# Causal attention with lookahead keys and a top-3 mixture-of-experts layer

A Trainium2 kernel in raw Bass, and a series of changes to it. Each change is traced through the code, then its result is given.

The kernel handles eight batches of 512 tokens, with eight attention heads per batch followed by fifteen routed experts and one shared expert. Each engine has its own instruction stream: SP moves data, the PE does matmuls and transposes, ScalarE and VectorE evacuate PSUM and do softmax, norms and routing, and GpSimd does SBUF-only elementwise work. Many fp32 operands are split into a high and a low part, so that three matmuls stand in for one. Heads 0 to 5 of the first batch run before a hardware loop; each trip then finishes one batch's attention, starts the next batch and interleaves the finished batch's experts with the next batch's heads. The eight PSUM banks are shared among many uses, and counted semaphores order every handover.

## The inputs

The reference program's inputs, by name, type and shape:

~~~text
L0_attn_x: float32 [8, 512, 128]
L0_attn_w_qkv: float32 [128, 6144]
L0_attn_w_out: float32 [1024, 128]
L0_ffn_router_W: float32 [128, 15]
L0_ffn_router_b: float32 [15]
L0_ffn_sW1: float32 [128, 128]
L0_ffn_sb1: float32 [128]
L0_ffn_sW2: float32 [128, 128]
L0_ffn_sb2: float32 [128]
L0_ffn_eW1: float32 [15, 128, 128]
L0_ffn_eb1: float32 [15, 128]
L0_ffn_eW2: float32 [15, 128, 128]
L0_ffn_eb2: float32 [15, 128]
~~~

## The kernel

This version passes the check below. Parts that the changes do not touch are left out, as marked.

~~~python
import concourse.bass as bass
from concourse import mybir
from contextlib import ExitStack
P = 128
B, S, D = 8, 512, 128
H = 8
NT = S // P
E = 15
EA = E + 1
TOPK = 3
SCALE = float(D) ** -0.5
EPS = 1e-5
MASKED = -1e30
BIG = 3e38
F32 = mybir.dt.float32
F32R = mybir.dt.float32r
FFN_HEAD = 4
LOOP_HEAD = 6
P_GROUPS = [3], [2], [1, 0]
ROWS = [3, 2, 1, 0]
QKVS = dict(qu=0, ku=1, vu=2, q=3, k=4, v=5)
def castle_moe(nc, x, w_qkv, w_out, router_w, router_b, s_w1, s_b1, s_w2, s_b2, e_w1, e_b1, e_w2, e_b2, out):
    ALU, ACT, AX = mybir.AluOpType, mybir.ActivationFunctionType, mybir.AxisListType
    ctx = ExitStack()
    with ctx:
        def sb(name, shape, dt=F32):
            return ctx.enter_context(nc.sbuf_tensor(name, shape, dt))
        def sem(name):
            return ctx.enter_context(nc.semaphore(name))
# ... lines 30 to 41 left out
        SILU_ROW = (NT - 1) * P
        SILU_SIZE = (NT - 1) * S + P
# ... lines 44 to 82 left out
        bank = [ctx.enter_context(nc.psum_tensor(f"bank{n}", [P, 512], F32)) for n in range(8)]
        b_att, b_q, b_u, b_la = bank[0], bank[1], bank[2], bank[3]
        b_rows, b_pt = bank[4:6], bank[6:8]
        VALUES_V = [1, 3, 8, 9, 10, 11, 12, 13]
        VALUES_A = [0, 2, 4, 5, 6, 7, 14, 15]
        VALUE_BANK = [5, 4, 7, 5, 4, 7, 5, 4, 7, 4, 5, 0, 1, 7, 6, 0]
        YE_BANK = [bank[6], bank[7], bank[3], bank[1]]
        CW_BEFORE, BIAS_BEFORE = 3, 5
        b_cw = bank[2]
        def value_bank(k):
            return bank[VALUE_BANK[k]]
# ... lines 94 to 102 left out
        for n in QKVS:
            s["w_" + n] = sem("w_" + n)
        def p_blocks(dst, src, rows):
            at = 0
            for i in rows:
# ... lines 108 to 110 left out
                       src[:, at:at + n * P].rearrange("p (j q) -> p j q", q=P))
                at += (i + 1) * P
        def p_bank(h, n):
            return (b_pt[0], b_pt[1], b_u if h >= H - 2 else b_q)[n]
        def normalise(dst, tiles, which=range(NT)):
            for t in which:
                last = nc.vector.tensor_scalar(dst[:, t, :], tiles[t], mv[:, t, 0:1], rstd[:, t:t + 1], ALU.subtract, ALU.mult)
            return last
# ... lines 119 to 123 left out
        xv = x.rearrange("b (t p) d -> b p t d", p=P)
        ov = out.rearrange("b (t p) d -> b p t d", p=P)
        order = ["qu", "ku", "q", "k", "v"]
        PRODUCT_BANK = [2, 3, 0, 6, 7, 1]
        products = [("mu", 0, 1), ("mq", 2, 3), ("wv", 4, None)]
        prod_dst = dict(mu=(mu_hi, mu_lo), mq=(mq_hi, mq_lo), wv=(wv_hi, wv_lo))
        @block.sync
        def _(sp):
            for n in order[0:2] + ["vu"] + order[2:]:
                if n == order[1]:
                    sp.dma_start(x_in[:, :, :], xv[0]).then_inc(s["x_loaded"], 16)
                sp.dma_start(w_raw[n], w_qkv[:, QKVS[n] * 1024:(QKVS[n] + 1) * 1024]).then_inc(s["w_" + n], 16)
            sp.dma_start(wo_raw[:, :, :], w_out.rearrange("(h p) n -> p h n", p=P)).then_inc(s["w_loaded"], 16)
            sp.dma_start(w1_raw[:, 0:E, :], e_w1.rearrange("e d n -> d e n")).then_inc(s["ffn_loaded"], 16)
            sp.dma_start(w1_raw[:, E, :], s_w1).then_inc(s["ffn_loaded"], 16)
            sp.dma_start(w2[:, 0:E, :], e_w2.rearrange("e d n -> d e n")).then_inc(s["ffn_loaded"], 16)
            sp.dma_start(w2[:, E, :], s_w2).then_inc(s["ffn_loaded"], 16)
            sp.dma_start(b1_raw[0:E, :], e_b1).then_inc(s["ffn_loaded"], 16)
            sp.dma_start(b1_raw[E:EA, :], s_b1.rearrange("(a n) -> a n", a=1)).then_inc(s["ffn_loaded"], 16)
            sp.dma_start(b2[0:E, :], e_b2).then_inc(s["ffn_loaded"], 16)
            sp.dma_start(b2[E:EA, :], s_b2.rearrange("(a n) -> a n", a=1)).then_inc(s["ffn_loaded"], 16)
            sp.dma_start(rw[:, :], router_w).then_inc(s["ffn_loaded"], 16)
            sp.dma_start(rb[:, :], router_b.partition_broadcast(P)).then_inc(s["stored"], 16)
            def load_x(b):
                sp.wait_ge(s["xn_ready"], b)
                sp.dma_start(x_in[:, :, :], xv[b]).then_inc(s["x_loaded"], 16)
            def load_residual(b):
                sp.wait_ge(s["x1_ready"], b)
                sp.dma_start(x_res[:, :, :], xv[b]).then_inc(s["res_loaded"], 16)
            def store(b):
                sp.wait_ge(s["result_ready"], b + 1)
                sp.dma_start(ov[b], result[:, :, :]).then_inc(s["stored"], 16)
            load_x(1)
            sp.dma_start(x_res[:, :, :], xv[0]).then_inc(s["res_loaded"], 16)
            with sp.Fori(0, B - 2) as b:
                load_x(b + 2)
                load_residual(b + 1)
                store(b)
            load_residual(B - 1)
            store(B - 2)
            store(B - 1)
            sp.wait_ge(s["stored"], 16 * (B + 1))
        @block.gpsimd
        def _(pool):
# ... lines 168 to 183 left out
            def inv_sqrt(n):
                pool.wait_ge(s["var_ready"], n)
                g.tensor_tensor(rstd[:, :], var_eps[:, :], half_power[:, :], ALU.pow).then_inc(s["rstd_ready"], 1)
            def whole(dst, hi, lo):
                return g.tensor_tensor(dst, hi.bitcast(F32), lo.bitcast(F32), ALU.add)
            def whole_x(n):
                pool.wait_ge(s["xlo_made"], n)
                whole(xn_t[:, :], xn_hi[:, :], xn_lo[:, :]).then_inc(s["xt_moved"], 1)
            def whole_y(b):
                pool.wait_ge(s["ylo_made"], b + 1)
                whole(y_t[:, :], y_hi[:, :], y_lo[:, :]).then_inc(s["yt_moved"], 1)
# ... lines 195 to 208 left out
            def head(b, h, masks=True, norm=None, routing=None):
                for n, i in enumerate(ROWS):
                    if n == 2 and routing is not None:
                        mask_ties(routing)
                    pool.reg_add(row_count, row_count, 1)
                    pool.wait_ge(s["consts_made"], 8)
                    pool.wait_ge(s["inv_made"], row_count)
                    g.tensor_scalar(probs[i], probs[i], row_inv[:, i:i + 1], 1.0,
                                    ALU.mult, ALU.mult).then_inc(s["row_normed"], 1)
                if norm is not None:
                    inv_sqrt(norm)
                if masks:
                    mask_silu(h + 1)
            def mask_ties(b):
                pool.wait_ge(s["ties_ready"], b + 1)
                pairs = [P, NT, E, E]
                g.tensor_tensor(tied[:, :, :, :], ties[:, :, :].unsqueeze(2).to_broadcast(pairs),
                                lower[:, :, :].unsqueeze(1).to_broadcast(pairs), ALU.mult).then_inc(s["ties_masked"], 1)
# ... lines 227 to 231 left out
            for h in range(LOOP_HEAD):
                head(0, h)
                if h < 2:
                    pool.wait_ge(s["w1_hi_made"], 1)
                    e = slice(h * EA // 2, (h + 1) * EA // 2)
                    g.tensor_tensor(w1_lo[:, e, :], w1_raw[:, e, :], w1_hi[:, e, :].bitcast(F32), ALU.subtract)\
                        .then_inc(s["w1_lo_made"], 1)
            with pool.Fori(0, B - 1) as b:
                for h in range(LOOP_HEAD, H):
# ... lines 241 to 252 left out
                head(B - 1, h, masks=h < H - 1)
            inv_sqrt(4 * B - 2)
            inv_sqrt(4 * B - 1)
            whole_y(B - 1)
            mask_ties(B - 1)
            inv_sqrt(4 * B)
        @block.tensor
        def _(pe):
            mm = nc.tensor.matmul
            def mm3(dst, a_hi, a_lo, c_hi, c_lo, start=True, stop=True, skip=False):
                mm(dst, a_lo, c_hi, start=start, stop=False, skip_group_check=skip)
                mm(dst, a_hi, c_lo, start=False, stop=False, skip_group_check=skip)
                return mm(dst, a_hi, c_hi, start=False, stop=stop, skip_group_check=skip)
            def tile(t):
                return slice(t * P, (t + 1) * P)
            def transpose_x():
                for t in range(NT):
                    last = nc.tensor.transpose(b_q[:, tile(t)], xn[:, t, :], ident[:, :])
                last.then_inc(s["xt_made"], 1)
            def value_group(k, b):
                before = [n for n in range(k) if VALUE_BANK[n] == VALUE_BANK[k]]
                if before:
                    wait_values(before[-1], b)
                elif VALUE_BANK[k] == 1:
                    pe.wait_ge(s["qlo_made"], H * b + 1)
                if k == 14:
                    pe.wait_ge(s["b1_moved"], 1)
                    if not isinstance(b, int):
                        pe.wait_ge(s["normed_made"], 2 * b - 1)
                hi, lo = ((wu_hi, wu_lo), (wv_hi, wv_lo))[k // 8]
                t, half = (k % 8) // 2, k % 2
                c = slice(half * 512, half * 512 + 512)
                mm3(value_bank(k)[:, :], xn_hi[:, tile(t)], xn_lo[:, tile(t)], hi[:, c], lo[:, c])\
                    .then_inc(s["val_made"], 1)
            def wait_values(k, b):
                if k in VALUES_V:
                    pe.wait_ge(s["val_moved_v"], len(VALUES_V) * b + VALUES_V.index(k) + 1)
                else:
                    pe.wait_ge(s["val_moved_a"], len(VALUES_A) * b + VALUES_A.index(k) + 1)
            def project_u(h):
                c = slice(h * D, (h + 1) * D)
                mm3(b_u[:, :], mu_hi[:, c], mu_lo[:, c], xn_hi[:, :], xn_lo[:, :]).then_inc(s["u_made"], 1)
            def project_q(h):
                c = slice(h * D, (h + 1) * D)
                mm3(b_q[:, :], mq_hi[:, c], mq_lo[:, c], xn_hi[:, :], xn_lo[:, :]).then_inc(s["q_made"], 1)
            def lookahead_logits(g1, first_of=None):
                pe.wait_ge(s["u_moved"], g1)
                if first_of is not None:
                    pe.wait_ge(s["xt_moved"], first_of + 1)
                if not isinstance(g1, int) or g1 > 1:
                    pe.wait_ge(s["silu_made"], g1 - 1)
                for t in range(NT):
                    last = mm(b_la[:, tile(t)], xn_t[:, tile(t)], qu_t[:, tile(t)], start=True, stop=True)
                last.then_inc(s["quku_made"], 1)
            def lookahead_sum(h, g1):
# ... lines 308 to 310 left out
                last.then_inc(s["su_made"], 1)
            def score_row(n):
                i = ROWS[n]
                w = (i + 1) * P
                mm3(b_rows[n % 2][:, 0:w], q_hi[:, tile(i)], q_lo[:, tile(i)], xn_hi[:, 0:w], xn_lo[:, 0:w])\
                    .then_inc(s["row_made"], 1)
            def transpose_rows(rows, dst, signal=True):
                at = 0
                for i in rows:
                    for j in range(i + 1):
                        last = nc.tensor.transpose(dst[:, at:at + P], probs[i][:, tile(j)], ident[:, :])
                        at += P
                last.then_inc(s["pt_made"], 1)
            def attend(h, j, first=False, end=False):
                c = slice(h * D, (h + 1) * D)
                if j == NT - 1:
                    return mm(b_att[:, j * P:S], vp_last[:, c], p_last[h % 2], start=first, stop=end, skip_group_check=True)
                at = slice(4 * j * P, (3 * j + NT) * P)
                return mm3(b_att[:, j * P:S], vp_hi[:, j, c], vp_lo[:, j, c], p_hi[h % 2][:, at], p_lo[h % 2][:, at],
                           start=first, stop=end, skip=True)
            def hidden_layer(e):
                mm3(b_rows[e % 2][:, :], w1_hi[:, e, :], w1_lo[:, e, :], y_hi[:, :], y_lo[:, :]).then_inc(s["hid_made"], 1)
            def output_layer(b, e):
                pe.wait_ge(s["hid_ready"], EA * b + e + 1)
                if e < 4 and not isinstance(b, int):
                    if e == 2:
                        pe.wait_ge(s["silu_made"], H * b + H + FFN_HEAD + 1)
                    else:
                        pe.wait_ge(s["pt_moved"], 3 * (H * b + H + FFN_HEAD) - {0: 2, 1: 1, 3: 0}[e])
                if e >= 4:
                    pe.wait_ge(s["ye_added"], EA * b + e - 3)
                for t in range(NT):
                    last = mm(YE_BANK[e % 4][:, tile(t)], hidden[e % 2][:, tile(t)], w2[:, e, :], start=True, stop=True)
                last.then_inc(s["ye_made"], 1)
            pe.wait_ge(s["consts_made"], 8)
            for k in range(10):
                m, half = k // 2, k % 2
                if half == 0:
                    pe.wait_ge(s["w_" + order[m]], 16)
                if k >= 4:
                    pe.wait_ge(s["wt_moved_a" if k % 2 == 0 else "wt_moved_v"], (k - 4) // 2 + 1)
                for n in range(4):
                    c = (half * 4 + n) * D
                    last = nc.tensor.transpose(bank[4 + k % 4][:, tile(n)], w_raw[order[m]][:, c:c + D], ident[:, :])
                last.then_inc(s["wt_made"], 1)
                if k == 3:
                    pe.wait_ge(s["xn_ready"], 1)
                    transpose_x()
            k = 0
            for name, left, right in products:
                moved = (left if right is None else right) + 1
                pe.wait_ge(s["wt_moved_a"], moved)
                pe.wait_ge(s["wt_moved_v"], moved)
                if right is None:
                    pe.wait_ge(s["w_loaded"], 16)
                    pe.wait_ge(s["xlo_made"], 1)
                for half in range(2):
                    for n in range(4):
                        h = half * 4 + n
# ... lines 370 to 372 left out
                    k += 1
            def head(b, h, finishing=None, finished=None):
                g0 = H * b + h
                pe.wait_ge(s["qlo_made"], g0 + 1)
                if h == 0:
                    wait_values(9, b)
                score_row(0)
                if h == 0:
                    wait_values(10, b)
                score_row(1)
                if finished is not None and h == FFN_HEAD:
                    pe.wait_ge(s["ye_added"], EA * finished + EA - 1)
                if h < H - 1:
                    lookahead_logits(g0 + 2)
                if h >= 2:
                    pe.wait_ge(s["pt_moved"], 3 * g0 - 1)
                    attend(h - 1, 2)
                    attend(h - 1, 3)
                if finishing is not None and h == 2:
                    router_logits(finishing)
                pe.wait_ge(s["row_maxed"], 4 * g0 + 1)
                score_row(2)
                pe.wait_ge(s["row_maxed"], 4 * g0 + 2)
# ... lines 396 to 400 left out
                    wait_values(15, b)
                if h:
                    pe.wait_ge(s["pt_moved"], 3 * g0)
                    attend(h - 1, 0, first=h == 1)
                if h == H - 1 and not isinstance(b, int):
                    pe.wait_ge(s["xn_ready"], b + 2)
                    transpose_x()
# ... lines 408 to 412 left out
                if finishing is not None and h == 2:
                    pe.wait_ge(s["logits_moved"], finishing + 1)
                pe.wait_ge(s["row_normed"], 4 * g0 + 1)
                if h == 0:
# ... lines 417 to 429 left out
                if finishing is not None and h == 1:
                    pe.wait_ge(s["ylo_made"], finishing + 1)
                    project_u(h + 2)
                if h < H - 2:
                    pe.wait_ge(s["qlo_made"], g0 + 2)
                pe.wait_ge(s["row_normed"], 4 * g0 + 4)
                transpose_rows(P_GROUPS[2], p_bank(h, 2))
            def transpose_x1n(b, dst):
                pe.wait_ge(s["x1n_ready"], b + 1)
                for t in range(NT):
                    last = nc.tensor.transpose(dst[:, tile(t)], x1n[:, t, :], ident[:, :])
                last.then_inc(s["yt_made"], 1)
            def router_logits(b):
                pe.wait_ge(s["yt_moved"], b + 1)
                for t in range(NT):
                    c = slice(t * 16, t * 16 + E)
                    last = mm(b_u[:, c], y_t[:, tile(t)], rw[:, :], start=True, stop=True)
                last.then_inc(s["logits_made"], 1)
            def transpose_gates(b):
                pe.wait_ge(s["cw_ready"], b + 1)
                if not isinstance(b, int):
                    pe.wait_ge(s["u_moved"], H * b + H + FFN_HEAD + 2)
                for t in range(NT):
                    last = nc.tensor.transpose(b_cw[0:EA, tile(t)], cw[:, t, :], ident[:, :])
                last.then_inc(s["cwt_made"], 1)
            def gated_biases(b):
                pe.wait_ge(s["cwt_moved"], b + 1)
                for t in range(NT):
                    last = mm(b_cw[:, tile(t)], cw_t[:, tile(t)], b2[:, :], start=True, stop=True)
                last.then_inc(s["bias_made"], 1)
            def experts(b):
                pe.wait_ge(s["w1_lo_made"], 2)
                pe.wait_ge(s["b1_moved"], 1)
                hidden_layer(0)
                hidden_layer(1)
                for e in range(EA):
                    if e == CW_BEFORE:
                        transpose_gates(b)
                    if e == BIAS_BEFORE:
                        gated_biases(b)
                    output_layer(b, e)
                    if e + 2 < EA:
                        hidden_layer(e + 2)
            def attend_last(b):
                pe.wait_ge(s["pt_moved"], 3 * (H * b + H) - 1)
                attend(H - 1, 2)
                attend(H - 1, 3)
                pe.wait_ge(s["pt_moved"], 3 * (H * b + H))
                attend(H - 1, 0)
                attend(H - 1, 1, end=True).then_inc(s["att_made"], 1)
            def attention_tokens(b):
                pe.wait_ge(s["att_moved"], b + 1)
                for t in range(NT):
                    last = nc.tensor.transpose(b_pt[0][:, tile(t)], att_t[:, tile(t)], ident[:, :])
                last.then_inc(s["atok_made"], 1)
            pe.wait_ge(s["splits_made"], 1)
            value_group(0, 0)
            value_group(1, 0)
            pe.wait_ge(s["prod_lo"], 6)
            for k in range(2, 8):
                value_group(k, 0)
            project_u(0)
            project_q(0)
# ... lines 493 to 501 left out
            pe.wait_ge(s["ffn_loaded"], 16 * 9)
            nc.tensor.transpose(b_pt[0][:, 0:EA], b1_raw[:, :], ident[0:EA, 0:EA]).then_inc(s["b1_made"], 1)
            for h in range(LOOP_HEAD):
                head(0, h)
            with pe.Fori(0, B - 1) as b:
                for h in range(LOOP_HEAD, H):
                    head(b, h)
                pe.wait_ge(s["xlo_made"], b + 2)
                value_group(0, b + 1)
                value_group(1, b + 1)
                pe.wait_ge(s["pt_moved"], 3 * (H * b + H) - 1)
                value_group(2, b + 1)
                value_group(3, b + 1)
                attend_last(b)
                project_u(0)
                value_group(4, b + 1)
                project_q(0)
                attention_tokens(b)
                value_group(5, b + 1)
                lookahead_logits(H * b + H + 1, first_of=b + 1)
                value_group(6, b + 1)
                value_group(7, b + 1)
                value_group(8, b + 1)
                wait_values(3, b + 1)
# ... lines 526 to 529 left out
                    value_group(k, b + 1)
                for h in range(FFN_HEAD):
                    head(b + 1, h, finishing=b)
                pe.wait_ge(s["qlo_made"], H * (b + 1) + FFN_HEAD + 1)
                experts(b)
                for h in range(FFN_HEAD, LOOP_HEAD):
                    head(b + 1, h, finished=b)
            for h in range(LOOP_HEAD, H):
                head(B - 1, h)
            attend_last(B - 1)
            attention_tokens(B - 1)
            transpose_x1n(B - 1, b_u)
            router_logits(B - 1)
            experts(B - 1)
        @block.scalar
        def _(act):
            a = nc.scalar.activation
            def move_x(n):
                act.wait_ge(s["xt_made"], n)
                a(xn_hi[:, :], b_q[:, :], ACT.Copy).then_inc(s["xhi_made"], 1)
            def move_values(k, made):
                act.wait_ge(s["val_made"], made)
                t, half = (k % 8) // 2, k % 2
                c = slice(half * 512, half * 512 + 512)
                if 8 <= k < 14:
                    a(vp_hi[:, t, c], value_bank(k)[:, :], ACT.Copy).then_inc(s["val_hi"], 1)
                else:
                    a(vu[:, t, c] if k < 8 else vp_last[:, c], value_bank(k)[:, :], ACT.Copy).then_inc(s["val_moved_a"], 1)
            def move_u(g1):
                act.wait_ge(s["u_made"], g1)
                a(qu_t[:, :], b_u[:, :], ACT.Copy).then_inc(s["u_moved"], 1)
            def q_high(g1):
                act.wait_ge(s["q_made"], g1)
                a(q_hi[:, :], b_q[:, :], ACT.Copy).then_inc(s["qhi_made"], 1)
            def tanh_logits(g1):
                act.wait_ge(s["quku_made"], g1)
                a(b_la[:, :], b_la[:, :], ACT.Tanh, scale=0.5).then_inc(s["tanh_la"], 1)
            def tanh_sums(g1):
                act.wait_ge(s["su_made"], g1)
                a(tanh_su[:, :, :], b_la[:, :].rearrange("p (t q) -> p t q", t=NT), ACT.Tanh, scale=-1.0)\
                    .then_inc(s["tanh_made"], 1)
# ... lines 571 to 577 left out
            for k in range(6):
                act.wait_ge(s["prod_made"], k + 1)
                hi = prod_dst[products[k // 2][0]][0]
                a(hi[:, (k % 2) * 512:(k % 2) * 512 + 512], bank[PRODUCT_BANK[k]][:, :], ACT.Copy,
                  scale=1.0 if k >= 4 else SCALE).then_inc(s["prod_hi"], 1)
            def head(b, h, finishing=None):
                g0 = H * b + h
                for n, i in enumerate(ROWS):
                    act.wait_ge(s["row_maxed"], 4 * g0 + n + 1)
                    a(probs[i], probs[i], ACT.Exp, bias=neg_max[:, i:i + 1], scale=-1.0,
                      accum_out=row_sum[:, i:i + 1]).then_inc(s["row_exped"], 1)
                    if n == 0 and h < H - 1:
                        tanh_logits(g0 + 2)
                    if n == 1 and h == 0:
                        move_values(14, 16 * b + 15)
                if finishing is not None and h == 1:
                    move_x1n(finishing, b_u)
                if h < H - 1:
                    tanh_sums(g0 + 2)
                    q_high(g0 + 2)
                    if h == 0:
                        move_values(15, 16 * b + 16)
                elif not isinstance(b, int):
                    move_x(b + 2)
                if finishing is not None and h == 2:
                    exp_gates(finishing)
                for n, rows in enumerate(P_GROUPS):
                    if n == 2 and h < H - 2:
                        move_u(g0 + 3)
                    act.wait_ge(s["pt_made"], 3 * g0 + n + 1)
                    if 3 in rows:
                        a(p_last[h % 2], b_pt[0][:, 3 * P:4 * P], ACT.Copy)
                    for dst, src in p_blocks(p_hi[h % 2], p_bank(h, n), rows):
                        last = a(dst, src, ACT.Copy)
                    last.then_inc(s["pt_hi"], 1)
            def move_x1n(b, src):
                act.wait_ge(s["yt_made"], b + 1)
                a(y_hi[:, :], src[:, :], ACT.Copy).then_inc(s["yhi_made"], 1)
            def exp_gates(b):
                act.wait_ge(s["logits_shifted"], b + 1)
                a(gates[:, :, :], logits[:, :, :], ACT.Exp).then_inc(s["gates_exped"], 1)
            def relu(b, e):
                act.wait_ge(s["hid_made"], EA * b + e + 1)
                a(hidden[e % 2][:, :], b_rows[e % 2][:, :], ACT.Relu, bias=b1[:, e:e + 1]).then_inc(s["hid_ready"], 1)
            def experts(b):
                for e in range(EA):
                    if e == CW_BEFORE + 2:
                        act.wait_ge(s["cwt_made"], b + 1)
                        a(cw_t[:, :], b_cw[0:EA, :], ACT.Copy).then_inc(s["cwt_moved"], 1)
                    relu(b, e)
            for k in (0, 2, 4, 5, 6, 7):
# ... lines 629 to 636 left out
            for k in range(12, 14):
                move_values(k, k + 1)
            act.wait_ge(s["b1_made"], 1)
            a(b1[:, :], b_pt[0][:, 0:EA], ACT.Copy).then_inc(s["b1_moved"], 1)
            a(w1_hi[:, :, :], w1_raw[:, :, :], ACT.Copy).then_inc(s["w1_hi_made"], 1)
            for h in range(LOOP_HEAD):
                head(0, h)
# ... lines 644 to 664 left out
                    head(b + 1, h)
            for h in range(LOOP_HEAD, H):
                head(B - 1, h)
            move_x1n(B - 1, b_u)
            exp_gates(B - 1)
            experts(B - 1)
        @block.vector
        def _(dve):
# ... lines 673 to 678 left out
            dve.reg_mov(row_count, 0)
            def norm_stats(tiles, which=range(NT)):
                for t in which:
                    last = v.bn_stats(stats[:, t, :], tiles[t])
                if t == NT - 1:
                    last.then_inc(s["stats_made"], 1)
            def norm_aggregate():
                dve.reg_add(norm_count, norm_count, 1)
                dve.wait_ge(s["consts_made"], 8)
                dve.wait_ge(s["stats_made"], norm_count)
                for t in range(NT):
                    last = v.bn_aggr(mv[:, t, :], stats[:, t, :])
                last.then_inc(s["mv_made"], 1)
                dve.wait_ge(s["mv_made"], norm_count)
                v.tensor_scalar(var_eps[:, :], mv[:, :, 1], EPS, None, ALU.add).then_inc(s["var_ready"], 1)
            def low_part(dst, src, hi):
                return v.tensor_tensor(dst, src, hi.bitcast(F32), ALU.subtract)
            def x_low(n):
                dve.wait_ge(s["xhi_made"], n)
                low_part(xn_lo[:, :], b_q[:, :], xn_hi[:, :]).then_inc(s["xlo_made"], 1)
            def move_values(k, made):
                dve.wait_ge(s["val_made"], made)
                v.tensor_copy(vu[:, k // 2, 512:1024], value_bank(k)[:, :]).then_inc(s["val_moved_v"], 1)
            def value_low(k, b):
                dve.wait_ge(s["val_hi"], 6 * b + k - 7)
                t, half = (k % 8) // 2, k % 2
                c = slice(half * 512, half * 512 + 512)
                low_part(vp_lo[:, t, c], value_bank(k)[:, :], vp_hi[:, t, c]).then_inc(s["val_moved_v"], 1)
# ... lines 707 to 712 left out
            def q_low(g1):
                dve.wait_ge(s["qhi_made"], g1)
                low_part(q_lo[:, :], b_q[:, :], q_hi[:, :]).then_inc(s["qlo_made"], 1)
            def lookahead(g1):
                dve.wait_ge(s["tanh_la"], g1)
                v.scalar_tensor_tensor(la_t[:, :, :], b_la[:, :].rearrange("p (t q) -> p t q", t=NT), 1.0,
                                       quarter[:, :, :], ALU.add, ALU.mult).then_inc(s["la_made"], 1)
            def silu(g1, h):
                dve.wait_ge(s["silu_zeroed"], 1)
                dve.wait_ge(s["tanh_made"], g1)
                v.scalar_tensor_tensor(diag[h % 2], tanh_su[:, :, :], 1.0, b_la[:, :].rearrange("p (t q) -> p t q", t=NT),
                                       ALU.subtract, ALU.mult).then_inc(s["silu_made"], 1)
# ... lines 725 to 730 left out
            for k in range(1, 10, 2):
                dve.wait_ge(s["wt_made"], k + 1)
                v.tensor_copy(w_t[:, k // 2, 512:1024], bank[4 + k % 4][:, :]).then_inc(s["wt_moved_v"], 1)
                if k == 3:
                    x_low(1)
                    dve.wait_ge(s["wu_hi_made"], 1)
                    low_part(wu_lo[:, :], w_raw["vu"], wu_hi[:, :]).then_inc(s["splits_made"], 1)
            for k in range(6):
                dve.wait_ge(s["prod_hi"], k + 1)
                hi, lo = prod_dst[products[k // 2][0]]
                c = slice((k % 2) * 512, (k % 2) * 512 + 512)
                v.scalar_tensor_tensor(lo[:, c], bank[PRODUCT_BANK[k]][:, :], 1.0 if k >= 4 else SCALE,
                                       hi[:, c].bitcast(F32), ALU.mult, ALU.subtract).then_inc(s["prod_lo"], 1)
            def max_row(n, h):
                i = ROWS[n]
                w = (i + 1) * P
                dve.reg_add(row_count, row_count, 1)
                dve.wait_ge(s["consts_made"], 8)
                dve.wait_ge(s["row_made"], row_count)
                v.tensor_tensor_reduce(out=probs[i], in0=b_rows[n % 2][:, 0:w], in1=neg_silu[h % 2][i],
                                       scale=-1.0, scalar=BIG, op0=ALU.add, op1=ALU.min,
                                       accum_out=neg_max[:, i:i + 1]).then_inc(s["row_maxed"], 1)
            def invert_sum(n, g0):
                i = ROWS[n]
                dve.wait_ge(s["row_exped"], 4 * g0 + n + 1)
                v.reciprocal(row_inv[:, i:i + 1], row_sum[:, i:i + 1]).then_inc(s["inv_made"], 1)
            def head(b, h, finishing=None, finished=None):
                g0 = H * b + h
                routing = h if finishing is not None else None
                dve.wait_ge(s["silu_masked"], g0 + 1)
                max_row(0, h)
                if routing == 3:
                    largest_gates()
                max_row(1, h)
                if routing == 3:
                    compare_gates()
                if h == 0:
                    value_low(13, b)
                if h not in (0, FFN_HEAD) or (h and isinstance(b, int)):
                    p_low(h - 1, 2, 3 * g0)
                if routing == 3:
# ... lines 772 to 774 left out
                if finishing is not None and h == 0:
                    dve.wait_ge(s["x1_ready"], finishing + 1)
                    stat_tiles, norm = x1_tiles, (x1n, x1_tiles, 4 * finishing + 4)
                if finishing is not None and h == 1:
                    ended = x1n, x1_tiles, s["x1n_ready"]
                if finished is not None and h == FFN_HEAD:
                    stat_tiles, norm = ffn_tiles, (normed, ffn_tiles, 4 * finished + 5)
                if finished is not None and h == FFN_HEAD + 1:
                    ended = normed, ffn_tiles, s["normed_made"]
                if h == H - 2 and not isinstance(b, int):
                    dve.wait_ge(s["x_loaded"], 16 * b + 32)
                    stat_tiles, norm = x_tiles, (xn, x_tiles, 4 * b + 2)
                if h == H - 1 and not isinstance(b, int):
                    ended = xn, x_tiles, s["xn_ready"]
                if stat_tiles and h != FFN_HEAD:
                    norm_stats(stat_tiles, (0, 1))
                if ended and h != FFN_HEAD + 1:
                    normalise(ended[0], ended[1], (2, 3)).then_inc(ended[2], 1)
                if h < H - 1:
                    lookahead(g0 + 2)
                invert_sum(1, g0)
                max_row(2, h)
                if routing == 2:
                    add_router_bias(finishing)
                max_row(3, h)
                if ended and h == FFN_HEAD + 1:
                    normalise(ended[0], ended[1], (2, 3)).then_inc(ended[2], 1)
                if routing == 2:
                    max_logit()
                if stat_tiles:
                    norm_stats(stat_tiles, range(4) if h == FFN_HEAD else (2, 3))
                invert_sum(2, g0)
                if routing == 2:
                    shift_logits()
# ... lines 809 to 837 left out
                if routing == 3:
                    choose_experts()
            def x1n_low(b, src):
                dve.wait_ge(s["yhi_made"], b + 1)
                low_part(y_lo[:, :], src[:, :], y_hi[:, :]).then_inc(s["ylo_made"], 1)
            wide, pairs = [P, NT, E], [P, NT, E, E]
            def step(ins):
                ins.then_inc(s["route_step"], 1)
                dve.reg_add(step_count, step_count, 1)
            def wait_step():
                dve.wait_ge(s["consts_made"], 8)
                dve.wait_ge(s["route_step"], step_count)
            def add_router_bias(b):
                dve.wait_ge(s["stored"], 16)
                dve.wait_ge(s["logits_made"], b + 1)
                raw = b_u[:, 0:NT * 16].rearrange("p (t e) -> p t e", t=NT)[:, :, 0:E]
                v.tensor_tensor(logits[:, :, :], raw, rb[:, :].unsqueeze(1).to_broadcast(wide), ALU.add)\
                    .then_inc(s["logits_moved"], 1)
                dve.reg_add(logit_count, logit_count, 1)
            def max_logit():
                dve.wait_ge(s["consts_made"], 8)
                dve.wait_ge(s["logits_moved"], logit_count)
                step(v.tensor_reduce(top[:, :], logits[:, :, :], AX.X, ALU.max))
            def shift_logits():
                wait_step()
                v.tensor_tensor(logits[:, :, :], logits[:, :, :], top[:, :].unsqueeze(2).to_broadcast(wide), ALU.subtract)\
                    .then_inc(s["logits_shifted"], 1)
            def sum_gates(b):
                dve.wait_ge(s["gates_exped"], b + 1)
                step(v.tensor_reduce(route_sum[:, :], gates[:, :, :], AX.X, ALU.add))
            def invert_gate_sum():
                wait_step()
                step(v.reciprocal(route_inv[:, :], route_sum[:, :]))
            def scale_gates():
                wait_step()
                step(v.tensor_tensor(gates[:, :, :], gates[:, :, :], route_inv[:, :].unsqueeze(2).to_broadcast(wide), ALU.mult))
            def largest_gates():
                wait_step()
                for t in range(NT):
                    last = v.max(top8[:, t, :], gates[:, t, :])
                step(last)
# ... lines 879 to 883 left out
            def count_above():
                wait_step()
                v.tensor_reduce(n_above[:, :], above[:, :, :], AX.X, ALU.add).then_inc(s["ties_ready"], 1)
            def rank_ties(b):
                dve.wait_ge(s["ties_masked"], b + 1)
                step(v.tensor_reduce(rank[:, :, :], tied[:, :, :, :], AX.X, ALU.add))
            def rank_all():
                wait_step()
                step(v.tensor_tensor(rank[:, :, :], rank[:, :, :], n_above[:, :].unsqueeze(2).to_broadcast(wide), ALU.add))
# ... lines 893 to 900 left out
            def experts(b):
                dve.wait_ge(s["cw_ready"], b + 1)
                for e in range(EA):
                    if e == BIAS_BEFORE:
                        dve.wait_ge(s["ye_added"], EA * b + e)
                        dve.wait_ge(s["bias_made"], b + 1)
                        v.tensor_tensor(ffn[:, :, :], b_cw[:, :].rearrange("p (t n) -> p t n", t=NT), ffn[:, :, :], ALU.add)\
                            .then_inc(s["bias_added"], 1)
                        dve.wait_ge(s["bias_added"], b + 1)
                    elif e:
                        dve.wait_ge(s["ye_added"], EA * b + e)
                    dve.wait_ge(s["ye_made"], EA * b + e + 1)
                    for t in range(NT):
                        made, weight = YE_BANK[e % 4][:, t * P:(t + 1) * P], cw[:, t, e:e + 1]
                        if e == 0:
                            last = v.tensor_scalar(ffn[:, t, :], made, weight, None, ALU.mult)
                        else:
                            last = v.scalar_tensor_tensor(ffn[:, t, :], made, weight, ffn[:, t, :], ALU.mult, ALU.add)
                    last.then_inc(s["ye_added"], 1)
                dve.wait_ge(s["ye_added"], EA * b + EA)
            def move_attention(b):
                dve.wait_ge(s["att_made"], b + 1)
                v.tensor_copy(att_t[:, :], b_att[:, :]).then_inc(s["att_moved"], 1)
            def norm_attention(b, n):
                dve.wait_ge(s["rstd_ready"], n)
                normalise(normed, att_tiles).then_inc(s["normed_made"], 1)
            for k in (1, 3):
                move_values(k, k + 1)
            q_low(1)
            lookahead(1)
            for k in range(8, 11):
                value_low(k, 0)
            silu(1, 0)
            for k in range(11, 13):
                value_low(k, 0)
            for h in range(LOOP_HEAD):
                head(0, h)
            with dve.Fori(0, B - 1) as b:
# ... lines 939 to 942 left out
                move_values(3, v0 + 3)
                move_attention(b)
                q_low(H * b + H + 1)
                dve.wait_ge(s["atok_made"], b + 1)
                norm_stats(att_tiles)
                lookahead(H * b + H + 1)
                norm_aggregate()
                value_low(8, b + 1)
                norm_attention(b, 4 * b + 3)
                silu(H * b + H + 1, 0)
                for k in range(9, 13):
                    value_low(k, b + 1)
                for h in range(FFN_HEAD):
                    head(b + 1, h, finishing=b)
# ... lines 957 to 962 left out
            move_attention(last_b)
            dve.wait_ge(s["atok_made"], last_b + 1)
            norm_stats(att_tiles)
            norm_aggregate()
            norm_attention(last_b, 4 * last_b + 2)
            dve.wait_ge(s["res_loaded"], 16 * last_b + 16)
            dve.wait_ge(s["normed_made"], 2 * last_b + 1)
            v.tensor_tensor(x1[:, :, :], normed[:, :, :], x_res[:, :, :], ALU.add).then_inc(s["x1_ready"], 1)
            dve.wait_ge(s["x1_ready"], last_b + 1)
            norm_stats(x1_tiles)
            norm_aggregate()
            dve.wait_ge(s["rstd_ready"], 4 * last_b + 3)
            normalise(x1n, x1_tiles).then_inc(s["x1n_ready"], 1)
            x1n_low(last_b, b_u)
            add_router_bias(last_b)
            max_logit()
            shift_logits()
            sum_gates(last_b)
# ... lines 981 to 987 left out
            keep_first_ties()
            choose_experts()
            experts(last_b)
            norm_stats(ffn_tiles)
            norm_aggregate()
            dve.wait_ge(s["rstd_ready"], 4 * last_b + 4)
            normalise(normed, ffn_tiles).then_inc(s["normed_made"], 1)
            dve.wait_ge(s["stored"], 16 * last_b + 16)
            dve.wait_ge(s["normed_made"], 2 * last_b + 2)
            v.tensor_tensor(result[:, :, :], normed[:, :, :], x1[:, :, :], ALU.add).then_inc(s["result_ready"], 1)
_INS = ["x", "w_qkv", "w_out", "router_W", "router_b", "sW1", "sb1", "sW2", "sb2", "eW1", "eb1", "eW2", "eb2"]
def kernel(**inputs):
# ... lines 1000 to 1004 left out
    for n in _INS:
        a = np.ascontiguousarray(inputs[("L0_attn_" if n in _INS[:3] else "L0_ffn_") + n])
        arrays[f"in_{n}"] = a
        args.append(nc.dram_tensor(f"in_{n}", a.shape, F32, kind="ExternalInput").ap())
    args.append(nc.dram_tensor("out", (B, S, D), F32, kind="ExternalOutput").ap())
# ... lines 1010 to 1012 left out
~~~

## The check

Each version is built for the chip and then run in the instruction-level simulator with its race detector on. The run must end, and the outputs must be finite and agree with the reference within bounds. A version can fail by a data race (a PSUM bank conflict among them), a semaphore race, a deadlock, NaN or inf, wrong values, a read of memory that it has not written, or a refusal by the build. The simulator fills memory that was never written with NaN and refuses most reads of bytes that still belong to an earlier tile.

## Change 1, to the kernel above

~~~diff
--- before.py
+++ after.py
@@ -253,7 +253,6 @@
                 head(B - 1, h, masks=h < H - 1)
             inv_sqrt(4 * B - 2)
             inv_sqrt(4 * B - 1)
-            whole_y(B - 1)
             mask_ties(B - 1)
             inv_sqrt(4 * B)
         @block.tensor
@@ -373,10 +372,11 @@
                     k += 1
             def head(b, h, finishing=None, finished=None):
                 g0 = H * b + h
-                pe.wait_ge(s["qlo_made"], g0 + 1)
-                if h == 0:
-                    wait_values(9, b)
-                score_row(0)
+                if not (finished is not None and h == FFN_HEAD):
+                    pe.wait_ge(s["qlo_made"], g0 + 1)
+                    if h == 0:
+                        wait_values(9, b)
+                    score_row(0)
                 if h == 0:
                     wait_values(10, b)
                 score_row(1)
@@ -432,6 +432,8 @@
                     project_u(h + 2)
                 if h < H - 2:
                     pe.wait_ge(s["qlo_made"], g0 + 2)
+                if finishing is not None and h == FFN_HEAD - 1:
+                    hidden_layer(0)
                 pe.wait_ge(s["row_normed"], 4 * g0 + 4)
                 transpose_rows(P_GROUPS[2], p_bank(h, 2))
             def transpose_x1n(b, dst):
@@ -458,15 +460,17 @@
                     last = mm(b_cw[:, tile(t)], cw_t[:, tile(t)], b2[:, :], start=True, stop=True)
                 last.then_inc(s["bias_made"], 1)
             def experts(b):
-                pe.wait_ge(s["w1_lo_made"], 2)
-                pe.wait_ge(s["b1_moved"], 1)
-                hidden_layer(0)
+                if isinstance(b, int):
+                    hidden_layer(0)
                 hidden_layer(1)
                 for e in range(EA):
                     if e == CW_BEFORE:
                         transpose_gates(b)
                     if e == BIAS_BEFORE:
                         gated_biases(b)
+                    if e == EA - 1 and not isinstance(b, int):
+                        pe.wait_ge(s["qlo_made"], H * b + H + FFN_HEAD + 1)
+                        score_row(0)
                     output_layer(b, e)
                     if e + 2 < EA:
                         hidden_layer(e + 2)
@@ -503,6 +507,8 @@
             nc.tensor.transpose(b_pt[0][:, 0:EA], b1_raw[:, :], ident[0:EA, 0:EA]).then_inc(s["b1_made"], 1)
             for h in range(LOOP_HEAD):
                 head(0, h)
+            pe.wait_ge(s["w1_lo_made"], 2)
+            pe.wait_ge(s["b1_moved"], 1)
             with pe.Fori(0, B - 1) as b:
                 for h in range(LOOP_HEAD, H):
                     head(b, h)
@@ -530,7 +536,6 @@
                     value_group(k, b + 1)
                 for h in range(FFN_HEAD):
                     head(b + 1, h, finishing=b)
-                pe.wait_ge(s["qlo_made"], H * (b + 1) + FFN_HEAD + 1)
                 experts(b)
                 for h in range(FFN_HEAD, LOOP_HEAD):
                     head(b + 1, h, finished=b)
@@ -604,6 +609,8 @@
                 for n, rows in enumerate(P_GROUPS):
                     if n == 2 and h < H - 2:
                         move_u(g0 + 3)
+                    if n == 2 and finishing is not None and h == FFN_HEAD - 1:
+                        relu(finishing, 0)
                     act.wait_ge(s["pt_made"], 3 * g0 + n + 1)
                     if 3 in rows:
                         a(p_last[h % 2], b_pt[0][:, 3 * P:4 * P], ACT.Copy)
@@ -620,7 +627,7 @@
                 act.wait_ge(s["hid_made"], EA * b + e + 1)
                 a(hidden[e % 2][:, :], b_rows[e % 2][:, :], ACT.Relu, bias=b1[:, e:e + 1]).then_inc(s["hid_ready"], 1)
             def experts(b):
-                for e in range(EA):
+                for e in range(0 if isinstance(b, int) else 1, EA):
                     if e == CW_BEFORE + 2:
                         act.wait_ge(s["cwt_made"], b + 1)
                         a(cw_t[:, :], b_cw[0:EA, :], ACT.Copy).then_inc(s["cwt_moved"], 1)
@@ -665,6 +672,8 @@
                     head(b + 1, h)
             for h in range(LOOP_HEAD, H):
                 head(B - 1, h)
+            act.wait_ge(s["yt_made"], B)
+            a(y_t[:, :], b_u[:, :], ACT.Copy).then_inc(s["yt_moved"], 1)
             move_x1n(B - 1, b_u)
             exp_gates(B - 1)
             experts(B - 1)
@@ -757,8 +766,9 @@
             def head(b, h, finishing=None, finished=None):
                 g0 = H * b + h
                 routing = h if finishing is not None else None
-                dve.wait_ge(s["silu_masked"], g0 + 1)
-                max_row(0, h)
+                if not (finished is not None and h == FFN_HEAD):
+                    dve.wait_ge(s["silu_masked"], g0 + 1)
+                    max_row(0, h)
                 if routing == 3:
                     largest_gates()
                 max_row(1, h)
@@ -909,6 +919,9 @@
                         dve.wait_ge(s["bias_added"], b + 1)
                     elif e:
                         dve.wait_ge(s["ye_added"], EA * b + e)
+                    if e == EA - 1 and not isinstance(b, int):
+                        dve.wait_ge(s["silu_masked"], H * b + H + FFN_HEAD + 1)
+                        max_row(0, FFN_HEAD)
                     dve.wait_ge(s["ye_made"], EA * b + e + 1)
                     for t in range(NT):
                         made, weight = YE_BANK[e % 4][:, t * P:(t + 1) * P], cw[:, t, e:e + 1]
~~~

The change moves the loop's hidden_layer(0) and its relu into the preceding head, moves score_row(0) and max_row(0) of head FFN_HEAD into experts, and fills the last y_t by copying b_u. Two things are to be checked: whether b_rows[0] has been read before each moved matmul overwrites it, and whether router_logits(B - 1) writes b_u only after move_x1n and x1n_low have read it.

`b_rows[0]` is bank 4, shared by `score_row(0)`, `score_row(2)` and the even hidden layers. In head 3 the PE passes `pe.wait_ge(s["qlo_made"], g0 + 2)` just before `hidden_layer(0)`. `q_low` waits for `qhi_made`, and ScalarE issues `q_high(g0 + 2)` behind its `row_maxed` waits up to `4 * g0 + 4`, so `max_row(2, h)` has read the bank. In `experts`, `score_row(0)` follows `output_layer(b, e)` at e = 14, whose `hid_ready` wait of 16b + 15 covers the relu of layer 14. Both moved matmuls are ordered.

At the tail ScalarE copies `b_u` into `y_t` and raises `yt_moved` to 8; only afterwards does `move_x1n(B - 1, b_u)` read `b_u`, and `x1n_low` later still. `router_logits(B - 1)` waits only for `yt_moved` at 8. The PE may therefore write `b_u`, bank 2, while `move_x1n` reads it on ScalarE.

A second fault follows: `hidden_layer(0)` in `experts(B - 1)` reads `y_hi` and `y_lo` with no wait on `ylo_made`. The PE issues it after the logits, so bank 2 is met first.

Verdict: it fails with a data race.

Result: the version failed with a data race.

~~~text
PsumBankConflict: PSUM bank conflict (core 0): PE WRITE(bank2) and the earlier Activation READ(bank2) both use PSUM bank 2, partitions 0-31, and nothing orders them: the earlier instruction is Activation instruction #1101 and engine PE is only synchronized with Activation instructions through #1100. Two engines may not access one 2048-byte PSUM bank within the same 32-partition quadrant at the same time, reads included and whether or not their bytes overlap (here partitions 0-127 on Activation and 0-127 on PE): the bank is one single-ported RAM per partition and the hardware does not arbitrate. On trn2 the NEFF runs to completion and NRT reports TRAINIUM_NC_ERROR_TYPE_PSUM_COLLISION (NRT_EXEC_COMPLETED_WITH_ERR, code 1004), a colliding read can return corrupted data and a colliding Activation or DVE write is mostly dropped; measured for every pairing of a PE write, an Activation read or write and a DVE read or write in one block, clean across quadrants and across banks. Order the two with a semaphore wait, or put them on different banks. (neuron-cc's scheduler fences such pairs, in a pass concourse does not run; Tile serializes the accesses to each PSUM bank.)
[cut]
~~~

## Change 2, to the kernel above

~~~diff
--- before.py
+++ after.py
@@ -430,7 +430,7 @@
                 if finishing is not None and h == 1:
                     pe.wait_ge(s["ylo_made"], finishing + 1)
                     project_u(h + 2)
-                if h < H - 2:
+                if h < H - 1:
                     pe.wait_ge(s["qlo_made"], g0 + 2)
                 pe.wait_ge(s["row_normed"], 4 * g0 + 4)
                 transpose_rows(P_GROUPS[2], p_bank(h, 2))
@@ -471,12 +471,10 @@
                     if e + 2 < EA:
                         hidden_layer(e + 2)
             def attend_last(b):
-                pe.wait_ge(s["pt_moved"], 3 * (H * b + H) - 1)
-                attend(H - 1, 2)
-                attend(H - 1, 3)
                 pe.wait_ge(s["pt_moved"], 3 * (H * b + H))
-                attend(H - 1, 0)
-                attend(H - 1, 1, end=True).then_inc(s["att_made"], 1)
+                for j in range(NT):
+                    last = attend(H - 1, j)
+                last.then_inc(s["att_made"], 1)
             def attention_tokens(b):
                 pe.wait_ge(s["att_moved"], b + 1)
                 for t in range(NT):
~~~

The change extends the qlo_made wait before the last transposes to head H - 2, and makes attend_last wait once, run j in ascending order and drop end=True. Two things are to be checked: whether q_low for head H - 1 can finish without those transposes, and whether b_att is complete and readable by move_attention when att_made is raised without end=True.

With g0 = 8b + 6, head 6 now waits for `qlo_made` at 8b + 8, the count that head 7 already asks for before `score_row(0)`. Between the two waits the PE issues only the `transpose_rows` of `P_GROUPS[2]`. ScalarE issues `q_high(g0 + 2)` ahead of every `pt_made` wait of the head. VectorE's `p_low(h - 1, 2, 3 * g0)` for that group comes in head 7 behind `max_row(1, h)`, whose scores the PE makes only past 8b + 8. So `q_low` needs nothing from these transposes.

`attend_last` waits for `pt_moved` at 24b + 24, which the kernel also waited for; in the kernel above, the `attend` calls now delayed raised no semaphore. All four j still add once to `b_att`. `att_made` sits on j = 3, issued last, and the Trainium skill's "TensorE: Matmul & The Clock Gate" states that matmuls complete in program order. `end` sets only `stop`, the group's `last_mm` mark, which the Trainium skill's "PSUM — Partial Sum Buffer" reports as without observable effect, and `attend` skips the group check. One increment per batch meets `dve.wait_ge(s["att_made"], b + 1)`, so `move_attention` reads a complete `b_att`.

Verdict: it passes the check.

Result: the version passed the check.

## Change 3, on top of change 2

~~~diff
--- before.py
+++ after.py
@@ -85,7 +85,7 @@
         b_rows, b_pt = bank[4:6], bank[6:8]
         VALUES_V = [1, 3, 8, 9, 10, 11, 12, 13]
         VALUES_A = [0, 2, 4, 5, 6, 7, 14, 15]
-        VALUE_BANK = [5, 4, 7, 5, 4, 7, 5, 4, 7, 4, 5, 0, 1, 7, 6, 0]
+        VALUE_BANK = [5, 4, 7, 5, 4, 7, 5, 4, 7, 0, 1, 4, 5, 7, 6, 0]
         YE_BANK = [bank[6], bank[7], bank[3], bank[1]]
         CW_BEFORE, BIAS_BEFORE = 3, 5
         b_cw = bank[2]
@@ -111,7 +111,7 @@
                        src[:, at:at + n * P].rearrange("p (j q) -> p j q", q=P))
                 at += (i + 1) * P
         def p_bank(h, n):
-            return (b_pt[0], b_pt[1], b_u if h >= H - 2 else b_q)[n]
+            return (b_pt[0], b_pt[1], b_u if h == H - 1 else b_q)[n]
         def normalise(dst, tiles, which=range(NT)):
             for t in which:
                 last = nc.vector.tensor_scalar(dst[:, t, :], tiles[t], mv[:, t, 0:1], rstd[:, t:t + 1], ALU.subtract, ALU.mult)
@@ -124,14 +124,13 @@
         xv = x.rearrange("b (t p) d -> b p t d", p=P)
         ov = out.rearrange("b (t p) d -> b p t d", p=P)
         order = ["qu", "ku", "q", "k", "v"]
-        PRODUCT_BANK = [2, 3, 0, 6, 7, 1]
+        PRODUCT_BANK = [4, 5, 6, 7, 2, 3]
         products = [("mu", 0, 1), ("mq", 2, 3), ("wv", 4, None)]
         prod_dst = dict(mu=(mu_hi, mu_lo), mq=(mq_hi, mq_lo), wv=(wv_hi, wv_lo))
         @block.sync
         def _(sp):
+            sp.dma_start(x_in[:, :, :], xv[0]).then_inc(s["x_loaded"], 16)
             for n in order[0:2] + ["vu"] + order[2:]:
-                if n == order[1]:
-                    sp.dma_start(x_in[:, :, :], xv[0]).then_inc(s["x_loaded"], 16)
                 sp.dma_start(w_raw[n], w_qkv[:, QKVS[n] * 1024:(QKVS[n] + 1) * 1024]).then_inc(s["w_" + n], 16)
             sp.dma_start(wo_raw[:, :, :], w_out.rearrange("(h p) n -> p h n", p=P)).then_inc(s["w_loaded"], 16)
             sp.dma_start(w1_raw[:, 0:E, :], e_w1.rearrange("e d n -> d e n")).then_inc(s["ffn_loaded"], 16)
@@ -375,10 +374,10 @@
                 g0 = H * b + h
                 pe.wait_ge(s["qlo_made"], g0 + 1)
                 if h == 0:
-                    wait_values(9, b)
+                    wait_values(11, b)
                 score_row(0)
                 if h == 0:
-                    wait_values(10, b)
+                    wait_values(12, b)
                 score_row(1)
                 if finished is not None and h == FFN_HEAD:
                     pe.wait_ge(s["ye_added"], EA * finished + EA - 1)
@@ -401,7 +400,7 @@
                     wait_values(15, b)
                 if h:
                     pe.wait_ge(s["pt_moved"], 3 * g0)
-                    attend(h - 1, 0, first=h == 1)
+                    attend(h - 1, 0)
                 if h == H - 1 and not isinstance(b, int):
                     pe.wait_ge(s["xn_ready"], b + 2)
                     transpose_x()
@@ -480,11 +479,10 @@
                 for t in range(NT):
                     last = nc.tensor.transpose(b_pt[0][:, tile(t)], att_t[:, tile(t)], ident[:, :])
                 last.then_inc(s["atok_made"], 1)
+            pe.wait_ge(s["prod_lo"], 6)
+            pe.wait_ge(s["xlo_made"], 1)
             pe.wait_ge(s["splits_made"], 1)
-            value_group(0, 0)
-            value_group(1, 0)
-            pe.wait_ge(s["prod_lo"], 6)
-            for k in range(2, 8):
+            for k in range(8):
                 value_group(k, 0)
             project_u(0)
             project_q(0)
@@ -514,9 +512,9 @@
                 project_u(0)
                 value_group(4, b + 1)
                 project_q(0)
-                attention_tokens(b)
                 value_group(5, b + 1)
                 lookahead_logits(H * b + H + 1, first_of=b + 1)
+                attention_tokens(b)
                 value_group(6, b + 1)
                 value_group(7, b + 1)
                 value_group(8, b + 1)
@@ -795,12 +793,10 @@
                 if routing == 2:
                     add_router_bias(finishing)
                 max_row(3, h)
-                if ended and h == FFN_HEAD + 1:
-                    normalise(ended[0], ended[1], (2, 3)).then_inc(ended[2], 1)
                 if routing == 2:
                     max_logit()
                 if stat_tiles:
-                    norm_stats(stat_tiles, range(4) if h == FFN_HEAD else (2, 3))
+                    norm_stats(stat_tiles, (2, 3))
                 invert_sum(2, g0)
                 if routing == 2:
                     shift_logits()
~~~

The change reassigns VALUE_BANK, p_bank and PRODUCT_BANK, reorders early loads and matmuls, drops attend's first flag, and trims the FFN norm steps in head. Two things are to be checked: whether the transposes in bank[4] and bank[5] are copied out before the first products overwrite them, and whether all four ffn_tiles still get fresh statistics and normalised rows, with normed_made raised.

The weight transposes go to `bank[4 + k % 4]`, so k = 8 uses bank 4 and k = 9 uses bank 5. Copies of even k are counted in `wt_moved_a`, so the copy of k = 8 is the fifth. The PE waited for a count of 3 before transposing k = 8, and `("mu", 0, 1)` asks only for `moved` = 2. `PRODUCT_BANK[0]` is now 4. With three copies counted, the first `mu` product may write bank 4 while ScalarE's copy of k = 8 out of that bank is still due. Nothing orders the PE write against the ScalarE read, and the transposed "v" weights can be lost. Bank 5 has the same gap against VectorE's copy of k = 9.

At `h == FFN_HEAD` the first `norm_stats` is skipped and the later one now covers only `(2, 3)`, so tiles 0 and 1 keep old statistics. At `FFN_HEAD + 1` the `normalise` of rows 2 and 3 is gone, and with it that head's increment of `normed_made`. This second fault lies in heads with `finished`, inside the loop, so bank 4 is met first.

Verdict: it fails with a data race.

Result: the version failed with a data race.

~~~text
PsumBankConflict: PSUM bank conflict (core 0): Activation READ(bank4) and the earlier PE WRITE(bank4) both use PSUM bank 4, partitions 0-31, and nothing orders them: the earlier instruction is PE instruction #48 and engine Activation is only synchronized with PE instructions through #40. Two engines may not access one 2048-byte PSUM bank within the same 32-partition quadrant at the same time, reads included and whether or not their bytes overlap (here partitions 0-127 on PE and 0-127 on Activation): the bank is one single-ported RAM per partition and the hardware does not arbitrate. On trn2 the NEFF runs to completion and NRT reports TRAINIUM_NC_ERROR_TYPE_PSUM_COLLISION (NRT_EXEC_COMPLETED_WITH_ERR, code 1004), a colliding read can return corrupted data and a colliding Activation or DVE write is mostly dropped; measured for every pairing of a PE write, an Activation read or write and a DVE read or write in one block, clean across quadrants and across banks. Order the two with a semaphore wait, or put them on different banks. (neuron-cc's scheduler fences such pairs, in a pass concourse does not run; Tile serializes the accesses to each PSUM bank.)
[cut]
~~~

## Change 4, to the kernel above

~~~diff
--- before.py
+++ after.py
@@ -129,9 +129,12 @@
         prod_dst = dict(mu=(mu_hi, mu_lo), mq=(mq_hi, mq_lo), wv=(wv_hi, wv_lo))
         @block.sync
         def _(sp):
-            for n in order[0:2] + ["vu"] + order[2:]:
-                if n == order[1]:
-                    sp.dma_start(x_in[:, :, :], xv[0]).then_inc(s["x_loaded"], 16)
+            for half in range(2):
+                sp.dma_start(w_raw[order[0]][:, half * 512:(half + 1) * 512],
+                             w_qkv[:, QKVS[order[0]] * 1024 + half * 512:QKVS[order[0]] * 1024 + (half + 1) * 512])\
+                    .then_inc(s["w_" + order[0]], 16)
+            sp.dma_start(x_in[:, :, :], xv[0]).then_inc(s["x_loaded"], 16)
+            for n in [order[1], "vu"] + order[2:]:
                 sp.dma_start(w_raw[n], w_qkv[:, QKVS[n] * 1024:(QKVS[n] + 1) * 1024]).then_inc(s["w_" + n], 16)
             sp.dma_start(wo_raw[:, :, :], w_out.rearrange("(h p) n -> p h n", p=P)).then_inc(s["w_loaded"], 16)
             sp.dma_start(w1_raw[:, 0:E, :], e_w1.rearrange("e d n -> d e n")).then_inc(s["ffn_loaded"], 16)
@@ -253,7 +256,6 @@
                 head(B - 1, h, masks=h < H - 1)
             inv_sqrt(4 * B - 2)
             inv_sqrt(4 * B - 1)
-            whole_y(B - 1)
             mask_ties(B - 1)
             inv_sqrt(4 * B)
         @block.tensor
@@ -345,8 +347,8 @@
             pe.wait_ge(s["consts_made"], 8)
             for k in range(10):
                 m, half = k // 2, k % 2
-                if half == 0:
-                    pe.wait_ge(s["w_" + order[m]], 16)
+                if half == 0 or m == 0:
+                    pe.wait_ge(s["w_" + order[m]], 16 * (half + 1))
                 if k >= 4:
                     pe.wait_ge(s["wt_moved_a" if k % 2 == 0 else "wt_moved_v"], (k - 4) // 2 + 1)
                 for n in range(4):
@@ -373,10 +375,11 @@
                     k += 1
             def head(b, h, finishing=None, finished=None):
                 g0 = H * b + h
-                pe.wait_ge(s["qlo_made"], g0 + 1)
-                if h == 0:
-                    wait_values(9, b)
-                score_row(0)
+                if not (finished is not None and h == FFN_HEAD):
+                    pe.wait_ge(s["qlo_made"], g0 + 1)
+                    if h == 0:
+                        wait_values(9, b)
+                    score_row(0)
                 if h == 0:
                     wait_values(10, b)
                 score_row(1)
@@ -432,6 +435,8 @@
                     project_u(h + 2)
                 if h < H - 2:
                     pe.wait_ge(s["qlo_made"], g0 + 2)
+                if finishing is not None and h == FFN_HEAD - 1:
+                    hidden_layer(0)
                 pe.wait_ge(s["row_normed"], 4 * g0 + 4)
                 transpose_rows(P_GROUPS[2], p_bank(h, 2))
             def transpose_x1n(b, dst):
@@ -458,15 +463,17 @@
                     last = mm(b_cw[:, tile(t)], cw_t[:, tile(t)], b2[:, :], start=True, stop=True)
                 last.then_inc(s["bias_made"], 1)
             def experts(b):
-                pe.wait_ge(s["w1_lo_made"], 2)
-                pe.wait_ge(s["b1_moved"], 1)
-                hidden_layer(0)
+                if isinstance(b, int):
+                    hidden_layer(0)
                 hidden_layer(1)
                 for e in range(EA):
                     if e == CW_BEFORE:
                         transpose_gates(b)
                     if e == BIAS_BEFORE:
                         gated_biases(b)
+                    if e == EA - 1 and not isinstance(b, int):
+                        pe.wait_ge(s["qlo_made"], H * b + H + FFN_HEAD + 1)
+                        score_row(0)
                     output_layer(b, e)
                     if e + 2 < EA:
                         hidden_layer(e + 2)
@@ -503,6 +510,8 @@
             nc.tensor.transpose(b_pt[0][:, 0:EA], b1_raw[:, :], ident[0:EA, 0:EA]).then_inc(s["b1_made"], 1)
             for h in range(LOOP_HEAD):
                 head(0, h)
+            pe.wait_ge(s["w1_lo_made"], 2)
+            pe.wait_ge(s["b1_moved"], 1)
             with pe.Fori(0, B - 1) as b:
                 for h in range(LOOP_HEAD, H):
                     head(b, h)
@@ -530,7 +539,6 @@
                     value_group(k, b + 1)
                 for h in range(FFN_HEAD):
                     head(b + 1, h, finishing=b)
-                pe.wait_ge(s["qlo_made"], H * (b + 1) + FFN_HEAD + 1)
                 experts(b)
                 for h in range(FFN_HEAD, LOOP_HEAD):
                     head(b + 1, h, finished=b)
@@ -604,6 +612,8 @@
                 for n, rows in enumerate(P_GROUPS):
                     if n == 2 and h < H - 2:
                         move_u(g0 + 3)
+                    if n == 2 and finishing is not None and h == FFN_HEAD - 1:
+                        relu(finishing, 0)
                     act.wait_ge(s["pt_made"], 3 * g0 + n + 1)
                     if 3 in rows:
                         a(p_last[h % 2], b_pt[0][:, 3 * P:4 * P], ACT.Copy)
@@ -620,7 +630,7 @@
                 act.wait_ge(s["hid_made"], EA * b + e + 1)
                 a(hidden[e % 2][:, :], b_rows[e % 2][:, :], ACT.Relu, bias=b1[:, e:e + 1]).then_inc(s["hid_ready"], 1)
             def experts(b):
-                for e in range(EA):
+                for e in range(0 if isinstance(b, int) else 1, EA):
                     if e == CW_BEFORE + 2:
                         act.wait_ge(s["cwt_made"], b + 1)
                         a(cw_t[:, :], b_cw[0:EA, :], ACT.Copy).then_inc(s["cwt_moved"], 1)
@@ -665,6 +675,8 @@
                     head(b + 1, h)
             for h in range(LOOP_HEAD, H):
                 head(B - 1, h)
+            act.wait_ge(s["yt_made"], B)
+            a(y_t[:, :], b_u[:, :], ACT.Copy).then_inc(s["yt_moved"], 1)
             move_x1n(B - 1, b_u)
             exp_gates(B - 1)
             experts(B - 1)
@@ -757,8 +769,9 @@
             def head(b, h, finishing=None, finished=None):
                 g0 = H * b + h
                 routing = h if finishing is not None else None
-                dve.wait_ge(s["silu_masked"], g0 + 1)
-                max_row(0, h)
+                if not (finished is not None and h == FFN_HEAD):
+                    dve.wait_ge(s["silu_masked"], g0 + 1)
+                    max_row(0, h)
                 if routing == 3:
                     largest_gates()
                 max_row(1, h)
@@ -909,6 +922,9 @@
                         dve.wait_ge(s["bias_added"], b + 1)
                     elif e:
                         dve.wait_ge(s["ye_added"], EA * b + e)
+                    if e == EA - 1 and not isinstance(b, int):
+                        dve.wait_ge(s["silu_masked"], H * b + H + FFN_HEAD + 1)
+                        max_row(0, FFN_HEAD)
                     dve.wait_ge(s["ye_made"], EA * b + e + 1)
                     for t in range(NT):
                         made, weight = YE_BANK[e % 4][:, t * P:(t + 1) * P], cw[:, t, e:e + 1]
~~~

The change loads w_raw["qu"] in two halves, moves hidden_layer(0), score_row(0) and max_row(0) across the boundary between head and experts, and fills the last y_t from b_u. Two things are to be checked: whether 16 on s["w_qu"] proves that the first half has landed, and whether router_logits(B - 1) writes b_u only after move_x1n and x1n_low have read it.

SP queues both halves of `w_raw["qu"]` back to back, each with `.then_inc(s["w_" + order[0]], 16)`, and waits for nothing in between. The PE waits for `16 * (half + 1)`: 16 before the k = 0 transposes, which read columns 0 to 511, and 32 before k = 1. The Trainium skill's "DMA: Bandwidth & Descriptors" states that up to sixteen engines finish independently and each adds one, and that a second DMA in flight on the same semaphore can fill the first one's count. Twelve increments of the first half and four of the second make 16 while four engines still owe data of the first half. So a count of 16 on `w_qu` does not prove that those columns have landed, and the wait can be met by either DMA.

At the tail ScalarE raises `yt_moved` to 8 with its copy of `b_u`, ahead of the reads by `move_x1n` and `x1n_low`. `router_logits(B - 1)` waits only for that 8, so it may overwrite `b_u` under them. This second fault comes after the loop, whereas the `w_qu` wait opens the PE's first transposes.

Verdict: it fails with a semaphore race.

Result: the version failed with a semaphore race.

~~~text
SemaphoreRace: PE (I-550) waits for semaphore $179 w_qu >= 16, which can be met by SP (I-52) (incremented it to 16) and also by SP (I-53) (incremented it to 32): on hardware the wait may pass after either.
~~~

## Change 5, to the kernel above

~~~diff
--- before.py
+++ after.py
@@ -802,7 +802,7 @@
                 if routing == 2:
                     max_logit()
                 if stat_tiles:
-                    norm_stats(stat_tiles, range(4) if h == FFN_HEAD else (2, 3))
+                    norm_stats(stat_tiles, (2, 3))
                 invert_sum(2, g0)
                 if routing == 2:
                     shift_logits()
@@ -931,7 +931,7 @@
             for k in range(8, 11):
                 value_low(k, 0)
             silu(1, 0)
-            for k in range(11, 13):
+            for k in range(11, 14):
                 value_low(k, 0)
             for h in range(LOOP_HEAD):
                 head(0, h)
@@ -943,14 +943,14 @@
                 move_values(3, v0 + 3)
                 move_attention(b)
                 q_low(H * b + H + 1)
+                lookahead(H * b + H + 1)
                 dve.wait_ge(s["atok_made"], b + 1)
                 norm_stats(att_tiles)
-                lookahead(H * b + H + 1)
                 norm_aggregate()
                 value_low(8, b + 1)
                 norm_attention(b, 4 * b + 3)
                 silu(H * b + H + 1, 0)
-                for k in range(9, 13):
+                for k in range(9, 14):
                     value_low(k, b + 1)
                 for h in range(FFN_HEAD):
                     head(b + 1, h, finishing=b)
~~~

The change narrows the norm_stats call at FFN_HEAD to tiles 2 and 3, extends the value_low loops before the heads to group 13, and moves lookahead ahead of the atok_made wait. Two things are to be checked: whether stats holds fresh entries for all four ffn_tiles when norm_aggregate reads it, and whether val_moved_v rises exactly len(VALUES_V) times per batch, as wait_values assumes.

At `h == FFN_HEAD` with `finished` set, `stat_tiles` is `ffn_tiles`. `if stat_tiles and h != FFN_HEAD:` skips tiles 0 and 1, and the later call now covers only `(2, 3)`. `stats_made` still rises at t = 3, so `norm_aggregate` reads old entries for tiles 0 and 1. That fault lies inside the loop; another comes ahead of it.

`VALUES_V` has 8 entries. Before the loop groups 1 and 3 give 2 increments and groups 8 to 13 give 6, so `val_moved_v` reaches 8; `head(0, 0)` still runs `value_low(13, b)` and makes 9. Both calls write columns 512 to 1023 of `vp_lo` at t = 2, on `val_hi` at 6. Between them VectorE waits for `silu_masked`, which masks `silu(1, 0)`, issued before group 11, and for `row_made`, whose scores follow `wait_values(9, b)` and `wait_values(10, b)`, counts 4 and 5. Neither wait reaches count 8, so the two writes of `vp_lo` are unordered.

Both store the same values, so that pair alone would not harm a chip. The extra count would: `wait_values(1, 1)` asks for 9, already met.

Verdict: it fails with a data race.

Result: the version failed with a data race.

~~~text
RaceCondition: Single-core race (core 0)
WRITE(vp_lo) without proper synchronization with prior op WRITE(vp_lo) which is DVE instruction #37, but this WRITE is only synchronized with DVE instructions through #34.
Prior Instruction I-3105 : DVE TensorTensor wait:S[val_hi]>=6 out=[dt.float32r@vp_lo_set+2560:[[3072, 128], [1, 512]]] in=[dt.float32@bank7_set:[[512, 128], [1, 512]], dt.float32@vp_hi_set+2560:[[3072, 128], [1, 512]]] op=AluOpType.subtract  update:S[val_moved_v]++1
Current Instruction I-3116 : DVE TensorTensor wait:S[val_hi]>=6 out=[dt.float32r@vp_lo_set+2560:[[3072, 128], [1, 512]]] in=[dt.float32@bank7_set:[[512, 128], [1, 512]], dt.float32@vp_hi_set+2560:[[3072, 128], [1, 512]]] op=AluOpType.subtract  update:S[val_moved_v]++1
~~~
